# A change to a kernel

A Trainium2 kernel in raw Bass. Each change is traced through the code before it is run; then its result is given, and at the end why.

## The inputs

From the reference program:

~~~python
kernel_name = 'mk_gnn_ffn_d2_gnn_r16_f707b8'
~~~

The reference program's inputs, by name, type and shape:

~~~text
x: float32 [3125, 256]
src: int32 [100000]
dst: int32 [100000]
edge_attr_64: float32 [100000, 64]
L0_gnn_W1: float32 [320, 512]
L0_gnn_b1: float32 [512]
L0_gnn_W2: float32 [512, 256]
L0_gnn_b2: float32 [256]
L0_ffn_gate_w: float32 [256, 16]
L0_ffn_gate_b: float32 [16]
L0_ffn_w1: float32 [16, 256, 512]
L0_ffn_w2: float32 [16, 256, 512]
L0_ffn_w3: float32 [16, 512, 256]
L1_gnn_W: float32 [256, 256]
L1_gnn_b: float32 [256]
L1_ffn_attention_mask: float32 [8, 1, 1, 256]
L1_ffn_wr: float32 [256, 1]
L1_ffn_br: float32 [1]
L1_ffn_w1: float32 [256, 1024]
L1_ffn_b1: float32 [1024]
L1_ffn_w2: float32 [1024, 256]
L1_ffn_b2: float32 [256]
~~~

## The kernel

This version passes the check below. Parts that the changes do not touch are left out, as marked.

~~~python
from contextlib import ExitStack
import concourse.bass as bass
from concourse import mybir
ALU = mybir.AluOpType
ACT = mybir.ActivationFunctionType
AX = mybir.AxisListType
F32 = mybir.dt.float32
BF16 = mybir.dt.bfloat16
F16 = mybir.dt.float16
I32 = mybir.dt.int32
U32 = mybir.dt.uint32
N = 3125
NT = 25
D = 256
# ... lines 15 to 17 left out
EC = 784
# ... lines 19 to 23 left out
KT = 44
KR = 126
# ... lines 26 to 34 left out
HID = 512
# ... lines 36 to 38 left out
YS = 1024.0
KEEP = 1561
NR = 13
LNEPS = 1e-5
NW = 3
# ... lines 44 to 50 stand in the diff
SUM_AT, SQ_AT, XT_AT, PART_AT = 4, 20, 41, 47
NCS = EC // 8
OHS = ((0, 9), (9, 18), (18, NT))
G0 = 4
HB = 28600
SHIFTS = (27, 23, 19, 15, 11, 7, 3, 0)
GROUPS = [list(range(a, min(a + 4, NT))) for a in range(0, NT, 4)]
COMB = [list(range(a, min(a + 2, NT))) for a in range(0, NT, 2)]
NSY = 3
NYV = 8
# ... lines 61 to 77 stand in the diff
    def __init__(self, arena, at=0):
        self.arena, self.at = arena, at
    def __call__(self, shape, dt=F32):
        n = 1
        for s in shape:
            n *= s
        words = n if dt not in (BF16, F16) else (n + 1) // 2
        assert self.at + words <= HB, (self.at, words)
        v = self.arena[:, self.at:self.at + words]
        self.at += words
        if dt in (BF16, F16):
            v = v.bitcast(dt)[:, 0:n]
        elif dt != F32:
            v = v.bitcast(dt)
        if len(shape) == 2:
            v = v.rearrange("p (a b) -> p a b", b=shape[1])
        elif len(shape) == 3:
            v = v.rearrange("p (a b c) -> p a b c", b=shape[1], c=shape[2])
        return v
class Lane:
    def __init__(self, e):
        self.e, self.got, self.n, self.at = e, {}, {}, None
    def wait_ge(self, sem, val):
        if val > self.got.get(sem.name, 0):
            self.e.wait_ge(sem, val)
            self.got[sem.name] = val
    def done(self, ins, sem):
        ins.then_inc(sem, 1)
        self.n[sem.name] = self.n.get(sem.name, 0) + 1
        self.at = (sem, self.n[sem.name])
        return self.at
    def hold(self):
        if self.at:
            self.wait_ge(*self.at)
def bc(ap, axis, n):
    v = ap.unsqueeze(axis)
    shape = list(v.shape)
    shape[axis] = n
    return v.broadcast_to(shape)
def row(v):
# ... lines 118 to 129 stand in the diff
    return PART_AT + 4 * h // 3
def before_slot(i, q):
    return G0 + ((NB8 - G0) * (4 * i + q)) // (4 * NS)
def program(nc, x, src, dst, attr, gW1, gb1, gW2, gb2, gate_w, gate_b, ew1, ew2, ew3,
            cW, cb, amask, wr, br, fw1, fb1, fw2, fb2, out):
    ctx = ExitStack()
    with ctx:
        def sb(name, shape, dt=F32):
            return ctx.enter_context(nc.sbuf_tensor(name, shape, dt))
        def sem(name):
            return ctx.enter_context(nc.semaphore(name))
        def sems(name, n):
            return [sem(f"{name}{i}") for i in range(n)]
        PS = [ctx.enter_context(nc.psum_tensor(f"ps{i}", [128, 512], F32)) for i in range(8)]
        X = sb("X", [128, NT, D])
        XB = sb("XB", [128, NT, D])
        ident = sb("ident", [128, 128])
# ... lines 147 to 163 left out
        cWT = sb("cWT", [128, 2, D])
        cbr = sb("cbr", [128, D])
# ... lines 166 to 169 left out
        CB = sb("CB", [128, SLP], BF16)
        BB = sb("BB", [128, SLP], BF16)
        dinv = sb("dinv", [128, NT])
        st6 = sb("st6", [128, NT, 6])
        mv = sb("mv", [128, NT, 2])
        rs = sb("rs", [128, NT])
# ... lines 176 to 178 left out
        epsc = sb("epsc", [128, 1])
# ... lines 180 to 194 left out
        ones16 = sb("ones16", [128, 128], F16)
# ... lines 196 to 205 left out
        nod = sb("nod", [128, KT])
        spread = sb("spread", [128, KR])
        cnt42 = sb("cnt42", [128, KT])
        cnt128 = sb("cnt128", [128, NSB])
        yidx = sb("yidx", [128, KT], U32)
# ... lines 211 to 218 left out
        arena = sb("arena", [128, HB])
        xt_d = nc.dram_tensor("xt_scr", [NT * 128, D], F32).ap()
        y2_d = nc.dram_tensor("y2_scr", [NT * 256, D], F32).ap()
        a_d = nc.dram_tensor("a_scr", [SL * 75 * 128], F16).ap()
        xh_d = nc.dram_tensor("xh_scr", [NT * 128, D], F32).ap()
        x3_d = nc.dram_tensor("x3_scr", [NT * 128, D], F32).ap()
        y_d = nc.dram_tensor("y_scr", [NT * 128, 512], F16).ap()
# ... lines 226 to 228 left out
        ca = Cut(arena)
        azf = ca([D])
        srci, s1, s2 = (ca([EC], I32) for _ in range(3))
        flags = ca([5, SLP], F16)
# ... lines 233 to 237 left out
        assert ca.at <= D + 3 * EC + NT * 256
        ca = Cut(arena, D + 3 * EC + NT * 256)
# ... lines 240 to 243 left out
        sp2 = ca([KR])
# ... lines 245 to 249 left out
        Di = Cut(arena, ca.at)([GE], I32)
        Df = Cut(arena, ca.at + GE)([GE])
# ... lines 252 to 258 left out
        TOP = HB - 3 * SLP
        assert ca.at <= TOP
        io16j = Cut(arena, TOP)([SLP], F16)
        counts = Cut(arena, TOP + SLP // 2)([SLP])
        ca = Cut(arena, TOP)
# ... lines 264 to 268 left out
        ca = Cut(arena, 10240)
        cWn = ca([2, D])
        weights_at = ca.at
# ... lines 272 to 277 left out
        mlp_end = ca.at
        part = Cut(arena, D + 3 * EC)([NT * 256])
        assert D + 3 * EC + NT * 256 <= 10240
        def part_of(g, c):
            n = 128 * len(GROUPS[g])
            if c < 2:
                return part[:, 1024 * g + n * c:1024 * g + n * c + n]
            return XB[:, GROUPS[g][0]:GROUPS[g][-1] + 1, :].rearrange("p t d -> p (t d)")[:, n * (c - 2):n * (c - 1)]
        ca = Cut(arena, mlp_end)
# ... lines 287 to 300 left out
        assert ca.at <= TOP
        ca = Cut(arena, weights_at)
        W1 = ca([NW, 2, HID])
        W2 = ca([NW, 2, HID])
        yb = ca([4, D])
        ca2 = Cut(arena, ca.at)
        W3 = Cut(arena, 3072)([NW, 4, D])
        ca = Cut(arena)
# ... lines 309 to 311 left out
        hid = ca([2, HID])
        assert ca.at <= 3072
        ohs = Cut(arena, 3072)([NT, 128, 2], BF16)
        mov = Cut(arena, 3072 + NT * 128)([NT * 2, 64, 2], BF16)
        ca3 = Cut(arena, 3072 + NT * 256)
        ids1, ids2, ids3 = ca3([NS]), ca3([NS]), ca3([NS])
        assert ca3.at <= 10240
# ... lines 319 to 322 left out
        ohb = ca2([4 * OHR, 128, 2], BF16)
        ohb_end = ca2.at
        ohl = ca2([4 * 4, 128, 2], BF16)
        ohh = ca2([4 * 4, NT, 2], BF16)
        ev = Cut(arena, 6144)([NEV, 16, 128], F16)
# ... lines 328 to 337 stand in the diff
        wm = ca([NT])
        ca = Cut(arena)
        XT3 = ca([2, 2, 512])
        HT3 = ca([8, 512])
        xg = ca([NR, D])
# ... lines 343 to 347 left out
        cnt3 = ca([15])
# ... lines 349 to 367 left out
        assert ca.at <= KT * 256 + NT * 256
        ld_src, ld_w0, ld_w1, ld_f, ld_cw, ld_x = (sem("ld_" + n) for n in ("src", "w0", "w1", "f", "cw", "x"))
        st_dc, st_zero, st_cnt, ld_cnt, ld_D, ld_DS = (
            sem(n) for n in ("st_dc", "st_zero", "st_cnt", "ld_cnt", "ld_D", "ld_DS"))
# ... lines 372 to 375 left out
        st_xt = sem("st_xt")
        ld_e1, ld_e2, ld_e3 = sems("ld_e1_", NW), sems("ld_e2_", NW), sems("ld_e3_", NW)
        ld_xs = sems("ld_xs", 4)
        st_ys = sems("st_ys", 4)
        ld_g = sems("ld_g", RG)
        ld_ab = sems("ld_ab", NAB)
        st_x3, st_out, st_fin = sem("st_x3"), sem("st_out"), sem("st_fin")
# ... lines 383 to 401 stand in the diff
            eng.dma_start(Di[0:96, :], dst[0:96 * GE].rearrange("(p c) -> p c", c=GE)).then_inc(ld_D, 16)
            eng.dma_start(Di[96:NG - 1, :], row(dst[96 * GE:cut0])).then_inc(ld_D, 16)
            eng.dma_start(Di[NG - 1:NG, PADS:GE], row(dst[cut0:NE])).then_inc(ld_D, 16)
            e.wait_ge(v_pad, 1)
# ... lines 406 to 411 left out
            for k in range(NQ):
# ... lines 413 to 436 left out
                if k == 21:
                    e.wait_ge(a_once, A_CNT)
# ... lines 439 to 450 left out
                if k == 30:
                    eng.dma_start(cbr[:, :], row(cb).broadcast_to([128, D])).then_inc(ld_w1, 16)
# ... lines 453 to 463 left out
            for g in GROUPS:
                a, b = g[0], g[-1] + 1
                e.wait_ge(a_xh1, b)
                eng.dma_start(xt_d[a * 128:b * 128, :].rearrange("(t p) d -> p t d", p=128), XB[:, a:b, :]).then_inc(st_xt, 16)
            def expert_weights(i):
                s, m = i % NW, lane_slot(i)
                e.wait_ge(v_once, V_EI)
                e.wait_ge(v_once, V_SLOT)
# ... lines 472 to 491 left out
            def adjacency_out(m):
                n = min(16, SL - 16 * m)
                e.wait_ge(a_adj, 4 * m + n // 4)
                eng.dma_start(a_d[m * 16 * 75 * 128:(m * 16 + n) * 75 * 128].rearrange("(s p b) -> p s b", p=75, b=128),
                              ev[0:75, m % NEV, 0:n, :]).then_inc(st_A[m % NEV], 16)
            def adjacency(n, k):
                o = n * KT + k
                cols = len(PASSES[n]) * 128
# ... lines 500 to 502 left out
                if o + AB0 >= NAB:
                    e.wait_ge(p_adj, SL // 4)
                e.wait_ge(p_k, o - NAB + 1)
                eng.dma_start(ab[0:KR, (o + AB0) % NAB, 0:cols],
                              a_d.rearrange("(r c) -> r c", c=NT * 128)[k * KR:(k + 1) * KR,
                                                                      PASSES[n][0] * 128:PASSES[n][0] * 128 + cols]
                              ).then_inc(ld_ab[o % NAB], 16)
# ... lines 510 to 513 left out
            for i in range(NS + 1):
# ... lines 515 to 519 left out
                if i == NS - 2:
                    for k in range(NAB - AB0):
# ... lines 522 to 525 left out
            def pairs_in(g):
# ... lines 527 to 531 left out
                e.wait_ge(p_adj, SL // 4)
                if g >= RG:
                    e.wait_ge(v_c2, 2 * (COMB[g - RG][-1] + 1))
                for j in range(2):
                    eng.dma_start(gr[:, 2 * (g % RG):2 * (g % RG) + b - a, j * D:(j + 1) * D],
                                  y2_d[(j * NT + a) * 128:(j * NT + b) * 128, :].rearrange("(t p) d -> p t d", p=128)
                                  ).then_inc(ld_g[g % RG], 16)
            def y_out(g):
# ... lines 540 to 542 left out
                e.wait_ge(v_yl, b)
                eng.dma_start(y_d[a * 128:b * 128, :].rearrange("(t p) d -> p t d", p=128), yhl[:, a:b, :]).then_inc(st_y[g % NSY], 16)
            for g in range(RG):
                pairs_in(g)
            for g in range(len(COMB)):
                y_out(g)
                if g + RG < len(COMB):
                    pairs_in(g + RG)
                for k in (NAB - AB0 + 2 * g - 2, NAB - AB0 + 2 * g - 1):
                    if g:
                        adjacency(0, k)
            for n in range(len(PASSES)):
                for k in range(KT):
                    if n or k >= NAB - AB0 + 2 * len(COMB) - 2:
                        adjacency(n, k)
            e.wait_ge(st_x3, 16 * 2 * NP_)
            e.wait_ge(st_out, 16 * (NP_ + 2))
            e.wait_ge(st_fin, 16 * NR)
        def pool_program(eng):
            e = Lane(eng)
            def iota(ap, pattern, sem_, base=0, cm=0):
                eng.iota(ap, pattern=pattern, base=base, channel_multiplier=cm,
                         allow_small_or_imprecise_dtypes=True).then_inc(sem_, 1)
            eng.memset(neg1[:, :], -1).then_inc(g_iota, 1)
            iota(iop[:, :], [[0, 1]], g_iota, cm=1)
# ... lines 568 to 574 left out
            iota(nod[:, :], [[KR, KT]], g_iota, base=3, cm=1)
            iota(spread[:, :], [[1, KR]], g_iota, cm=-3)
# ... lines 577 to 589 left out
            e.wait_ge(v_once, V_IDX)
# ... lines 591 to 596 left out
            def tokens(i):
                m = lane_slot(i)
                e.wait_ge(v_once, V_IDS)
# ... lines 600 to 605 left out
            for i in range(NS):
# ... lines 607 to 609 left out
                e.wait_ge(v_yb, i + 1)
                eng.indirect_dma_start(
                    y2_d, bass.IndirectOffsetOnAxis(ap=tok_out[:, m:m + 1], axis=0), yb[:, i % 4, :], None,
                    bounds_check=NT * 256 - 1, oob_is_err=False).then_inc(st_ys[i % 4], 16)
            for k in range(KT):
                for g in range((y_rows(k) - 1) // 256 + 1):
                    e.wait_ge(st_y[g % NSY], 16 * (g // NSY + 1))
                e.wait_ge(p_k, k - NYV + 1)
                for i in range(NEV):
                    e.wait_ge(st_A[i], 16 * len(range(i, (SL + 15) // 16, NEV)))
                eng.indirect_dma_start(yv[0:KR, k, :], None, y_d[0:y_rows(k), :],
                                       bass.IndirectOffsetOnAxis(ap=yidx[0:KR, k:k + 1], axis=0)).then_inc(ld_yv[k % NYV], 16)
            def results(g):
                a, b = g[0], g[-1] + 1
                e.wait_ge(v_res, b)
                eng.dma_start(xh_d[a * 128:b * 128, :].rearrange("(t p) d -> p t d", p=128), XB[:, a:b, :]).then_inc(st_x3, 16)
                eng.dma_start(x3_d[a * 128:b * 128, :].rearrange("(t p) d -> p t d", p=128), X[:, a:b, :]).then_inc(st_x3, 16)
                f = min(b, NT - 1)
                if a < f:
                    eng.dma_start(out[a * 128:f * 128, :].rearrange("(t p) d -> p t d", p=128), X[:, a:f, :]).then_inc(st_out, 16)
                if b == NT:
                    for i, j in ((0, 48), (48, N - (NT - 1) * 128)):
                        eng.dma_start(out[(NT - 1) * 128 + i:(NT - 1) * 128 + j, :], X[i:j, NT - 1, :]).then_inc(st_out, 16)
            for pr in ALL_PAIRS:
                results(pr)
            def pull(r, into, frm, sem_):
                e.wait_ge(v_once, V_GID)
                e.wait_ge(st_x3, 16 * 2 * NP_)
                e.wait_ge(p_k, KT * len(PASSES))
                eng.indirect_dma_start(into[:, r, :], None, frm,
                                       bass.IndirectOffsetOnAxis(ap=gid[:, r:r + 1], axis=0)).then_inc(sem_, 16)
            def selected(r):
                pull(r, xg, xh_d, ld_xg[IN3[r]])
            def residual(r):
                pull(r, x3g, x3_d, ld_xs[IN3[r]])
            def result(r):
                e.wait_ge(v_y, r + 1)
                e.wait_ge(v_once, V_SID)
                e.wait_ge(st_out, 16 * (NP_ + 2))
                eng.indirect_dma_start(
                    out, bass.IndirectOffsetOnAxis(ap=sid[:, r:r + 1], axis=0), x3g[:, r, :], None,
                    bounds_check=N - 1, oob_is_err=False).then_inc(st_fin, 16)
            for r in range(5):
                selected(r)
            e.wait_ge(p_h3, 6)
            residual(0)
            for j in range(4):
                e.wait_ge(p_h3, 9 + 2 * j)
                selected(5 + j)
                e.wait_ge(p_h3, 10 + 2 * j)
# ... lines 660 to 664 left out
            for j in range(4):
                e.wait_ge(p_h3, 17 + 2 * j)
# ... lines 667 to 672 left out
        def scalar_program(eng):
# ... lines 674 to 678 left out
            def normalize(t, sem_):
                eng.activation(XB[:, t, :], X[:, t, :], ACT.Identity, bias=nm[:, t:t + 1],
                               scale=rs[:, t:t + 1]).then_inc(sem_, 1)
            def x_turned(t):
                e.wait_ge(p_xt, t + 1)
                eng.activation(XB[:, t, :], PS[7][:, 0:256], ACT.Identity).then_inc(a_xt, 1)
            def parts_out(*units):
                for u in units:
                    e.wait_ge(p_part, units[-1] + 1)
                    e.wait_ge(a_xt, GROUPS[u // 4][-1] + 1)
                    eng.activation(part_of(u // 4, u % 4), PS[u % 4][:, 0:128 * len(GROUPS[u // 4])], ACT.Identity).then_inc(a_part, 1)
            e.wait_ge(v_goff, 2)
            for m in range(NQ):
                if m == 13:
                    e.wait_ge(p_once, P_CNT)
                    for q in range(4):
                        ins = eng.activation(counts[0:1, 480 * q:480 * q + 480], PS[q][0:1, 0:480], ACT.Identity)
                    ins.then_inc(a_once, 1)
# ... lines 697 to 703 left out
                if m + 1 < NQ:
                    eng.activation(carry[:, m % 2, :], PS[4 + m % 3][:, 0:65], ACT.Identity,
                                   scale=keep[:, m + 1:m + 2]).then_inc(a_cry, 1)
                e.wait_ge(a_seg, m)
                eng.activation(agg[:, bass.ds(window, 1), :].rearrange("p a b -> p (a b)"), PS[4 + m % 3][:, 0:65],
                               ACT.Identity).then_inc(a_seg, 1)
                for t in range(2 * (m - SUM_AT), min(2 * (m - SUM_AT) + 2, NT)):
                    if t >= 0:
                        e.wait_ge(ld_x, 48)
                        eng.activation(XB[:, t, :], X[:, t, :], ACT.Identity, scale=1.0 / D,
                                       accum_out=mv[:, t, 0:1]).then_inc(a_sum, 1)
                for t in range(2 * (m - SQ_AT), min(2 * (m - SQ_AT) + 2, NT)):
                    if t >= 0:
                        e.wait_ge(v_once, V_NM0)
                        e.wait_ge(a_sum, t + 1)
                        eng.activation(XB[:, t, :], X[:, t, :], ACT.Square, bias=nm[:, t:t + 1],
                                       accum_out=mv[:, t, 1:2]).then_inc(a_sq, 1)
                if m == SQ_AT + 13:
                    e.wait_ge(a_sq, NT)
                    eng.activation(rs[:, :], mv[:, :, 1], ACT.Sqrt, bias=epsc[:, 0:1], scale=1.0 / D).then_inc(a_rs, 1)
                if XT_AT - 1 <= m < XT_AT - 1 + NT:
                    e.wait_ge(v_once, V_SHIFT0)
                    normalize(m - XT_AT + 1, a_xh0)
            def turned(gi):
                if gi < NGR:
# ... lines 729 to 732 left out
                    eng.activation(CT[0:64, gi % 2, 0:n], PS[7][0:64, 0:n], ACT.Identity).then_inc(a_ct, 1)
            def gate_in(gi, c):
                if 0 <= gi < NGR:
# ... lines 736 to 739 left out
                    eng.activation(XT1[:, c, 0:n], PS[c][:, 0:n], ACT.Identity).then_inc(a_xt1, 1)
            def relu(gi, c):
                if gi < NGR:
                    n = 128 * len(GROUPS[gi])
                    e.wait_ge(v_hp, 4 * gi + c + 1)
                    eng.activation(HT[:, gi % 2, c, 0:n], HT[:, gi % 2, c, 0:n], ACT.Relu,
                                   bias=b1g[:, c:c + 1]).then_inc(a_ht, 1)
            turned(0)
            for gi in range(NGR + 2):
# ... lines 749 to 755 left out
                if 0 < gi <= NGR:
# ... lines 757 to 759 left out
                    eng.activation(rs[:, a:b], mv[:, a:b, 1], ACT.Sqrt, bias=epsc[:, 0:1]).then_inc(a_rs, 1)
                    e.wait_ge(v_nm1, gi)
                    for t in g:
                        normalize(t, a_xh1)
            e.wait_ge(v_ex, 1)
            eng.activation(two_e[:, :, :], two_e[:, :, :], ACT.Exp).then_inc(a_once, 1)
# ... lines 766 to 768 left out
            eng.dma_start(f2, fw2.rearrange("(k p) n -> p k n", p=128)).then_inc(ld_f, 16)
            for h in range(2):
                to = (CB, BB)[h]
                for q in range(4):
                    n = min(512, SLP - 512 * q)
# ... lines 774 to 780 stand in the diff
                eng.activation(xT[:, i % 2, :], PS[4][:, 0:256], ACT.Identity).then_inc(a_xT, 1)
            def adjacency(first, end):
                for h in range(2 * first, 2 * end):
                    m = h // 4
                    e.wait_ge(p_adj, h + 1)
                    if m >= NEV:
                        e.wait_ge(st_A[m % NEV], 16 * (m // NEV))
                    eng.activation(ev[0:75, m % NEV, 4 * (h % 4):4 * (h % 4) + 4, :],
                                   PS[ABANK[h % 3]][0:75, :].rearrange("p (s b) -> p s b", b=128),
                                   ACT.Identity).then_inc(a_adj, 1)
            adjacency(0, G0)
            tokens_turned(0)
            for i in range(NS):
# ... lines 794 to 797 left out
                e.wait_ge(v_hid, i)
                eng.activation(hs, PS[0][:, :], ACT.Silu).then_inc(a_silu, 1)
                adjacency(before_slot(i, 1), before_slot(i + 1, 0))
            e.wait_ge(v_once, V_DEG)
            eng.activation(dinv[:, :], dinv[:, :], ACT.Sqrt).then_inc(a_once, 1)
            for gi, g in enumerate(COMB):
                a, b = g[0], g[-1] + 1
                e.wait_ge(v_ag2, b)
                eng.activation(rs[:, a:b], mv[:, a:b, 1], ACT.Sqrt, bias=epsc[:, 0:1]).then_inc(a_rs, 1)
                e.wait_ge(st_xt, 16 * NGR)
                e.wait_ge(v_nm2, gi + 1)
                for t in g:
                    normalize(t, a_xn)
                    e.wait_ge(a_xn, t + 1)
# ... lines 812 to 833 stand in the diff
                    e.wait_ge(p_xt3, 2 * gi + c + 1)
                    e.wait_ge(p_h3, 8 * (gi - 1))
                    e.wait_ge(p_k, KT * len(PASSES))
                    eng.activation(XT3[:, gi % 2, c, 0:n], PS[c][:, 0:n], ACT.Identity).then_inc(a_xt3, 1)
            selected_turned(0)
            for gi, g in enumerate(GROUPS3):
                n = 128 * len(g)
                for c in range(8):
                    e.wait_ge(p_h3, 8 * gi + c + 1)
                    if gi:
                        e.wait_ge(p_y3, GROUPS3[gi - 1][-1] + 1)
                    eng.activation(HT3[:, c, 0:n], PS[3 + c % 2][:, 0:n], ACT.Gelu_apprx_tanh,
                                   bias=fb1c[:, c:c + 1]).then_inc(a_h3, 1)
                if gi + 1 < len(GROUPS3):
                    selected_turned(gi + 1)
        def vector_program(eng):
            e = Lane(eng)
            def own(ins):
                e.done(ins, v_own)
            def stats(t, sem_):
# ... lines 854 to 856 left out
                e.done(eng.bn_aggr(mv[:, t, :], st6[:, t, :]), sem_)
            def shift(a, b, sem_):
                e.hold()
                own(eng.reciprocal(rs[:, a:b], rs[:, a:b]))
                e.hold()
                e.done(eng.scalar_tensor_tensor(nm[:, a:b], mv[:, a:b, 0], -1.0, rs[:, a:b], ALU.mult, ALU.mult), sem_)
# ... lines 863 to 867 left out
            own(eng.memset(epsc[:, :], LNEPS))
# ... lines 869 to 872 left out
            own(eng.tensor_scalar(ident[:, :], iof[:, :], iop[:, 0:1], None, ALU.is_equal))
# ... lines 874 to 885 left out
            e.done(eng.tensor_scalar(padc[:, :], iop[:, :], float(N - (NT - 1) * 128), None, ALU.is_ge), v_once)
# ... lines 887 to 891 left out
            e.done(eng.tensor_copy(Df[0:NG, :], Di[0:NG, :]), v_once)
# ... lines 893 to 909 left out
            def columns_one():
# ... lines 911 to 917 left out
                e.done(eng.tensor_scalar(cidx[:, :], cnt128[:, :], -1.0, None, ALU.add), v_once)
            def rows_of_y():
                e.wait_ge(p_once, P_ROW)
                own(eng.scalar_tensor_tensor(nod[0:KR, :], PS[2][0:KR, 0:KT], -3.0, nod[0:KR, :], ALU.mult, ALU.add))
                e.hold()
                e.done(eng.tensor_scalar(yidx[0:KR, :], nod[0:KR, :], float(NT * 128 - 1), None, ALU.min), v_once)
# ... lines 924 to 946 left out
            for k in range(0, NQ, 2):
# ... lines 948 to 963 left out
                if k == 36:
                    e.wait_ge(a_rs, 1)
# ... lines 966 to 991 left out
            for gi in range(NGR + 2):
# ... lines 993 to 997 left out
                if 0 < gi <= NGR:
# ... lines 999 to 1011 left out
                    e.wait_ge(a_rs, RS1 + gi)
# ... lines 1013 to 1077 left out
            for a, b in OHS:
                e.done(eng.tensor_tensor(ohs[:, a:b, :, :], bc(iob2[:, :, :], 1, b - a), bc(sv[:, 0, a:b, :], 2, 128), ALU.is_equal),
                       v_once)
# ... lines 1081 to 1090 left out
            e.done(eng.memset(newx[:, LANE0[2]:LANE0[2] + 1], 1), v_once)
# ... lines 1092 to 1100 left out
            e.done(eng.tensor_scalar(tok_in[:, :], ids3, -1.0, 0.0, ALU.add, ALU.max), v_once)
# ... lines 1102 to 1104 left out
            def onehots(g):
                e.wait_ge(a_cols, 8)
                e.wait_ge(p_adj, 2 * (g - OHR + 1))
                o = 4 * (g % OHR)
                cols = [c[:, 8 * g:8 * g + 8].rearrange("p (g r) -> p g r", r=2) for c in (CB, BB)]
                own(eng.tensor_tensor(ohc[:, o:o + 4, :, :], bc(iob2[:, 0:75, :], 1, 4), bc(cols[0], 2, 75), ALU.is_equal))
                e.done(eng.tensor_tensor(ohb[:, o:o + 4, :, :], bc(iob2[:, :, :], 1, 4), bc(cols[1], 2, 128), ALU.is_equal),
                       v_onehot)
# ... lines 1113 to 1127 left out
            e.wait_ge(a_once, A_EXP)
# ... lines 1129 to 1135 left out
            for i in range(NS + 1):
                if i < NS:
# ... lines 1138 to 1141 left out
                    e.done(eng.tensor_tensor(hid[:, i % 2, :], hs, PS[2][:, :], ALU.mult), v_hid)
                    make_until(before_slot(i + 1, 2))
                if i:
# ... lines 1145 to 1147 left out
                    e.done(eng.tensor_copy(yb[:, (i - 1) % 4, :], PS[6][:, 0:256]), v_yb)
# ... lines 1149 to 1152 left out
                if 2 * i == NCS + 2:
                    e.wait_ge(p_deg, NCS)
                    own(eng.tensor_copy(dinv[:, :], PS[3][:, 0:NT]))
                    e.hold()
                    e.done(eng.tensor_tensor(dinv[:, NT - 1:NT], dinv[:, NT - 1:NT], padc[:, :], ALU.add), v_once)
            e.wait_ge(a_once, A_DEG)
            e.done(eng.reciprocal(dinv[:, :], dinv[:, :]), v_once)
            for gi in range(len(COMB) + 1):
                if gi < len(COMB):
                    g = COMB[gi]
                    a, b = g[0], g[-1] + 1
                    e.wait_ge(ld_g[gi % RG], 32 * (gi // RG + 1))
                    for j in range(2):
                        if j:
                            e.wait_ge(v_c2, 2 * a + len(g))
                        for t in g:
                            e.done(eng.scalar_tensor_tensor(X[:, t, :], gr[:, 2 * (gi % RG) + t - a, 256 * j:256 * j + 256],
                                                            top[:, t, j:j + 1], X[:, t, :], ALU.mult, ALU.add), v_c2)
# ... lines 1171 to 1174 left out
                    for t in g:
                        e.done(eng.bn_aggr(mv[:, t, :], st6[:, t, :]), v_ag2)
                if gi:
                    for t in COMB[gi - 1]:
                        e.wait_ge(a_yh, t + 1)
                        e.done(eng.scalar_tensor_tensor(yhl[:, t, 256:512], XB[:, t, :], YS, yhl[:, t, 0:256],
                                                        ALU.mult, ALU.subtract), v_yl)
                if gi < len(COMB):
                    e.wait_ge(a_rs, RS2 + gi + 1)
                    own(eng.reciprocal(rs[:, a:b], rs[:, a:b]))
                    e.hold()
# ... lines 1186 to 1204 stand in the diff
                                                 op0=ALU.mult, op1=ALU.add, accum_out=wsum[:, t:t + 1]))
# ... lines 1206 to 1225 stand in the diff
            own(eng.tensor_copy(wm, wsum))
            own(eng.tensor_scalar(jk[:, 0:1], padc[:, :], -1.0, 1.0, ALU.mult, ALU.add))
            own(eng.tensor_scalar(jk[:, 1:2], padc[:, :], -3.0e38, None, ALU.mult))
            def pads_last(ap):
                e.hold()
# ... lines 1231 to 1236 left out
            e.done(eng.tensor_scalar(vv, wm, 0.0, 0.0, ALU.is_ge, ALU.add, accum_out=cnt3[:, 0:1]), v_cnt3)
            e.wait_ge(p_tot, 1)
# ... lines 1239 to 1243 left out
            own(eng.tensor_scalar(vv, wsum, one[:, 0:1], None, ALU.mult))
# ... lines 1245 to 1247 left out
            for r, sh in enumerate(SHIFTS):
# ... lines 1249 to 1254 left out
                e.done(eng.tensor_reduce(cnt3[:, 0:n], cmp3[:, 0:n, :], AX.X, ALU.add), v_cnt3)
                e.wait_ge(p_tot, r + 2)
# ... lines 1257 to 1268 left out
            e.done(eng.tensor_scalar(two[:, NT:2 * NT], wm, one[:, 4:5], None, ALU.is_equal), v_once)
# ... lines 1270 to 1300 left out
            e.done(eng.tensor_tensor(rid[:, :, NR:2 * NR], hi1, bc(iob25[:, :], 2, NR), ALU.mult), v_once)
# ... lines 1302 to 1306 left out
            e.done(eng.tensor_copy(gid, ids), v_once)
            own(eng.tensor_scalar(late[:, :], late[:, :], float(KEEP), 100000.0, ALU.is_ge, ALU.mult))
            e.hold()
            e.done(eng.tensor_tensor(sid, ids, late[:, :], ALU.add), v_once)
            for gi, g in enumerate(GROUPS3):
                for r in g:
                    e.wait_ge(ld_xg[gi], 16 * len(g))
                    e.hold()
                    own(eng.tensor_tensor_reduce(out=jk, in0=xg[:, r, :], in1=wrr[:, :], scale=1.0, scalar=0.0,
# ... lines 1316 to 1318 left out
                for r in g:
                    e.wait_ge(p_y3, r + 1)
# ... lines 1321 to 1326 left out
        def tensor_program(eng):
# ... lines 1328 to 1330 left out
            e.wait_ge(v_once, V_DF)
# ... lines 1332 to 1344 left out
            def x_turned(t):
# ... lines 1346 to 1348 left out
                eng.transpose(PS[7][:, 0:128], XB[:, t, 0:128], ident[:, :])
                eng.transpose(PS[7][:, 128:256], XB[:, t, 128:256], ident[:, :]).then_inc(p_xt, 1)
            def x_part(h):
                u, i = h // 2, h % 2
                g, c = GROUPS[u // 4], u % 4
                e.wait_ge(v_once, V_YIDX)
# ... lines 1355 to 1361 left out
            for m in range(NQ):
# ... lines 1363 to 1379 left out
                if m == 29:
                    e.wait_ge(v_once, V_IDX)
                    e.wait_ge(ld_cnt, 32)
                    e.wait_ge(a_once, A_CNT)
                    eng.matmul(PS[2][0:KR, 0:KT], spread[0:42, :], cnt42[0:42, :], start=True, stop=True).then_inc(p_once, 1)
# ... lines 1385 to 1389 left out
            def turn(bank, tiles, src_of, parts, sem_):
# ... lines 1391 to 1412 left out
            for gi in range(NGR + 2):
# ... lines 1414 to 1419 left out
                if 0 < gi <= NGR:
                    g, s = GROUPS[gi - 1], (gi - 1) % 2
                    for j, t in enumerate(g):
# ... lines 1423 to 1438 left out
                if 0 <= gi - 2 < NGR:
                    g = GROUPS[gi - 2]
                    e.wait_ge(v_lg, gi - 2)
                    for j, t in enumerate(g):
# ... lines 1443 to 1447 left out
            e.wait_ge(v_once, V_M)
            for b, lhs in ((1, onesb), (0, upto)):
                for k in range(2):
                    ins = eng.matmul(PS[b][:, 0:NX * NT], lhs[:, :], Mk[:, :, k], start=(k == 0), stop=(k == 1))
            ins.then_inc(p_once, 1)
            e.wait_ge(v_once, V_COLS)
            e.wait_ge(a_ht, 4 * NGR)
            e.wait_ge(v_x1, NT)
            for h in range(2):
                for q in range(4):
                    e.wait_ge(a_cols, 4 * h + q - 1)
                    for k in range(4 * q, min(4 * q + 4, NSB)):
                        ins = eng.transpose(PS[4 + q % 2][:, 128 * (k % 4):128 * (k % 4) + 128], (Cf, Bf)[h][:, k, :], ident[:, :])
                    ins.then_inc(p_cols, 1)
            e.wait_ge(ld_cw, 16)
            e.wait_ge(a_ct, NGR)
            for a in range(2):
                for b in range(2):
                    ins = eng.transpose(PS[7][:, b * 256 + a * 128:b * 256 + a * 128 + 128],
                                        cWn[:, a, b * 128:(b + 1) * 128], ident[:, :])
            ins.then_inc(p_once, 1)
            for q, (a, b) in enumerate(OHS):
                e.wait_ge(v_once, (V_SLOT, V_SLOT1, V_SLOT2)[q])
# ... lines 1471 to 1476 left out
            def tokens_turned(i):
# ... lines 1478 to 1480 left out
                eng.transpose(PS[4][:, 0:128], xsb[:, i % 4, 0:128], ident[:, :])
                eng.transpose(PS[4][:, 128:256], xsb[:, i % 4, 128:256], ident[:, :]).then_inc(p_xT, 1)
            def adjacency(first, end):
                for g in range(first, end):
                    e.wait_ge(a_once, A_CW)
                    e.wait_ge(v_onehot, g + 1)
                    for x_ in range(2):
# ... lines 1488 to 1493 left out
                        ins.then_inc(p_adj, 1)
# ... lines 1495 to 1504 left out
            for i in range(NS + 1):
                if i + 1 < NS:
                    tokens_turned(i + 1)
                if i < NS:
# ... lines 1509 to 1512 left out
                    e.wait_ge(v_hid, i - 1)
# ... lines 1514 to 1522 left out
                    e.wait_ge(v_hid, i)
# ... lines 1524 to 1530 left out
                if i:
                    u = i - 1
                    s, v = u % NW, 16 * (u // NW + 1)
                    e.wait_ge(v_hid, u + 1)
                    e.wait_ge(ld_e3[s], v)
                    e.wait_ge(v_yb, u)
                    for c in range(4):
                        ins = eng.matmul(PS[6][:, 0:256], hid[:, u % 2, c * 128:(c + 1) * 128], W3[:, s, c, :],
                                         start=(c == 0), stop=(c == 3))
# ... lines 1540 to 1563 stand in the diff
            e.wait_ge(v_yb, NS)
            for n, tiles in enumerate(PASSES):
                for k in range(KT):
# ... lines 1567 to 1596 stand in the diff
            e.wait_ge(v_once, V_TWO)
            eng.matmul(PS[5][:, 0:2 * NT], tri[:, :], two, start=True, stop=True)
            eng.matmul(PS[6][:, 0:2 * NT], ones[:, :], two, start=True, stop=True).then_inc(p_once, 1)
            e.wait_ge(v_once, V_RID)
            e.wait_ge(v_x3, NT)
            for t in range(NT):
                ins = eng.matmul(PS[2][:, 0:2 * NR], ohr[:, t // 4, :, t % 4], rid[:, t, :], start=(t == 0), stop=(t == NT - 1))
# ... lines 1604 to 1610 stand in the diff
                    for j, r in enumerate(g):
                        e.wait_ge(ld_xg[IN3[r]], 16 * len(GROUPS3[IN3[r]]))
                        ins = eng.transpose(PS[c][:, j * 128:(j + 1) * 128], xg[:, r, c * 128:(c + 1) * 128], ident[:, :])
                    ins.then_inc(p_xt3, 1)
            selected_turned(0)
            for gi, g in enumerate(GROUPS3):
                n, s = 128 * len(g), gi % 2
                for c in range(8):
                    z = PS[3 + c % 2]
                    e.wait_ge(a_h3, 8 * gi + c - 1)
                    for i in range(2):
                        e.wait_ge(a_xt3, 2 * gi + i + 1)
                        ins = eng.matmul(z[:, 0:n], f1[:, i, c * 128:(c + 1) * 128], XT3[:, s, i, 0:n], start=(i == 0), stop=(i == 1))
                    ins.then_inc(p_h3, 1)
                if gi == 0:
                    selected_turned(1)
                for j, r in enumerate(g):
# ... lines 1628 to 1631 left out
                    e.wait_ge(v_once, V_SID)
                    for c in range(8):
                        e.wait_ge(a_h3, 8 * gi + c + 1)
                        ins = eng.matmul(z, HT3[:, c, j * 128:(j + 1) * 128], f2[:, c, :], start=(c == 0), stop=(c == 7))
                    ins.then_inc(p_y3, 1)
# ... lines 1637 to 1646 left out
def kernel(**inputs):
# ... lines 1648 to 1657 left out
    for i, (shape, dtype) in enumerate(_OUTS):
# ... lines 1659 to 1662 left out
~~~

## The check

Each version is built for the chip and then run in the instruction-level simulator with its race detector on. The run must end, and the outputs must be finite and agree with the reference within bounds. A version can fail by a data race, a semaphore race, a deadlock, NaN or inf, wrong values, a read of memory that it has not written, or a refusal by the build. The simulator fills memory that was never written with NaN and refuses most reads of bytes that still belong to an earlier tile.

## Change 1, to the kernel above

~~~diff
--- before.py
+++ after.py
@@ -44,7 +44,7 @@
 LANE0 = (0, 22, 43)
 RG = 4
 NAB = 8
-AB0 = 2
+AB0 = 3
 NEV = 4
 OHR = 8
 ABANK = (5, 7, 1)
@@ -61,17 +61,23 @@
 GROUPS3 = [[0]] + [list(range(a, a + 4)) for a in range(1, NR, 4)]
 IN3 = [gi for gi, g in enumerate(GROUPS3) for _ in g]
 NGR = len(GROUPS)
-PASSES = [list(range(0, 10)), list(range(10, 19)), list(range(19, 25))]
+PASSES = [list(range(0, 12)), list(range(12, 20)), list(range(20, 25))]
 PAIRS = [[p[i:i + 2] for i in range(0, len(p), 2)] for p in PASSES]
 ALL_PAIRS = [pr for p in PAIRS for pr in p]
 NP_ = len(ALL_PAIRS)
-TBANK = [7] * 10 + [7, 0, 1]
-OBANK = [3] * 5 + [6] * 5 + [6, 2, 7]
+SETS = [[[0, 1, 2, 3], [4, 5, 6, 7], [8, 9, 10, 11]], [[12, 13, 14, 15], [16, 17, 18, 19]], [[20, 21, 22], [23, 24]]]
+ALL_SETS = [g for p in SETS for g in p]
+SET_OF = [u for u, g in enumerate(ALL_SETS) for _ in g]
+SBANK = [(0, 1), (2, 3), (4, 5), (6, 7), (0, 1), (4, 5), (2, 3)]
+SROOM = [0, 1, 2, 0, 1, 2, 0]
+OBANK = [2] * 12 + [6] * 8 + [0] * 5
+LOOP_AT = 36
+ABW = 128 * len(PASSES[0])
 RS1 = 1
 RS2 = RS1 + NGR
 RS3 = RS2 + len(COMB)
-(V_CST, V_DF, V_NM0, V_IDX, V_YIDX, V_SHIFT0, V_COLS, V_M, V_SLOT, V_SLOT1, V_SLOT2, V_EI, V_IDS, V_DEG, V_DINV, V_TWO, V_RID,
- V_GID, V_SID) = range(1, 20)
+(V_CST, V_DF, V_NM0, V_IDX, V_YIDX, V_SHIFT0, V_COLS, V_M, V_SLOT, V_SLOT1, V_SLOT2, V_EI, V_IDS, V_DEG, V_DINV, V_WSUM, V_TWO, V_RID,
+ V_GID, V_SID) = range(1, 21)
 P_STA, P_CNT, P_ROW, P_POS, P_CW, P_IDS, P_TWO, P_RID = range(1, 9)
 A_CNT, A_EXP, A_CW, A_DEG = range(1, 5)
 class Cut:
@@ -118,12 +124,8 @@
     return v.rearrange("(a n) -> a n", a=1)
 def lane_slot(i):
     return LANE0[i % NW] + i // NW
-def accumulator(n, i):
-    if n == 0:
-        return i // 2, i % 2
-    if n == 1:
-        return (5 + i // 2, i % 2) if i < 4 else ((i - 4) // 2, i % 2)
-    return 3 + i // 2, i % 2
+def sets_until(n):
+    return sum(len(p) for p in SETS[:n + 1])
 def y_rows(k):
     return min(KR * (k + 1), NT * 128)
 def part_slot(h):
@@ -328,10 +330,12 @@
         ca = Cut(arena)
         yv = ca([KT, 512], F16)
         yhl = ca([NT, 512], F16)
-        ab = Cut(arena, HB - NAB * 640)([NAB, 1280], F16)
-        assert HB - NAB * 640 + AB0 * 640 >= ohb_end
+        ab = Cut(arena, HB - NAB * ABW // 2)([NAB, ABW], F16)
+        assert HB - NAB * ABW // 2 + AB0 * ABW // 2 >= ohb_end
         gr = Cut(arena, ca.at)([RG * 2, 512])
-        CT2 = ca([2, 2, 256])
+        assert ca.at + RG * 2 * 512 <= HB - NAB * ABW // 2
+        AT = ca([3, 2, 512])
+        identY = ca([128])
         cz = ca([2, D])
         jk = ca([D])
         wsum = ca([NT])
@@ -383,19 +387,19 @@
         ld_xg = sems("ld_xg", len(GROUPS3))
         g_iota = sem("g_iota")
         (a_part, a_seg, a_cry, a_sum, a_sq, a_rs, a_xh0, a_xt, a_ct, a_ht, a_xh1, a_xt1, a_once, a_cols, a_xT, a_silu, a_adj,
-         a_xn, a_yh, a_ct2, a_xh3, a_xt3, a_h3, a_scl) = (sem("a_" + n) for n in (
+         a_xn, a_yh, a_set, a_xh3, a_xt3, a_h3) = (sem("a_" + n) for n in (
             "part", "seg", "cry", "sum", "sq", "rs", "xh0", "xt", "ct", "ht", "xh1", "xt1", "once", "cols", "xT", "silu", "adj",
-            "xn", "yh", "ct2", "xh3", "xt3", "h3", "scl"))
+            "xn", "yh", "set", "xh3", "xt3", "h3"))
         (v_own, v_once, v_pad, v_goff, v_cmp, v_drel, v_r1, v_oh, v_lo, v_agg, v_hp, v_ohl, v_x1, v_ag1, v_nm1, v_lg, v_ex,
-         v_hid, v_yb, v_onehot, v_c2, v_ag2, v_nm2, v_yl, v_ev, v_x3, v_ag3, v_nm3, v_res, v_cnt3,
+         v_hid, v_yb, v_onehot, v_c2, v_ag2, v_nm2, v_yl, v_set, v_x3, v_ag3, v_nm3, v_res, v_cnt3,
          v_y) = (sem("v_" + n) for n in (
             "own", "once", "pad", "goff", "cmp", "drel", "r1", "oh", "lo", "agg", "hp", "ohl", "x1", "ag1", "nm1", "lg", "ex",
-            "hid", "yb", "onehot", "c2", "ag2", "nm2", "yl", "ev", "x3", "ag3", "nm3", "res", "cnt3",
+            "hid", "yb", "onehot", "c2", "ag2", "nm2", "yl", "set", "x3", "ag3", "nm3", "res", "cnt3",
             "y"))
         (p_once, p_drel, p_seg, p_part, p_deg, p_xt, p_tp, p_hid, p_out, p_gt, p_gm, p_xT, p_h1, p_h2, p_y,
-         p_cols, p_adj, p_k, p_t3, p_conv, p_tot, p_xt3, p_h3, p_y3) = (sem("p_" + n) for n in (
+         p_cols, p_adj, p_k, p_conv, p_tot, p_xt3, p_h3, p_y3) = (sem("p_" + n) for n in (
             "once", "drel", "seg", "part", "deg", "xt", "tp", "hid", "out", "gt", "gm", "xT", "h1", "h2", "y",
-            "cols", "adj", "k", "t3", "conv", "tot", "xt3", "h3", "y3"))
+            "cols", "adj", "k", "conv", "tot", "xt3", "h3", "y3"))
         def sync_program(eng):
             e = Lane(eng)
             cut0 = (NG - 1) * GE
@@ -774,7 +778,7 @@
                     e.wait_ge(p_cols, 4 * h + q + 1)
                     eng.activation(to[:, 512 * q:512 * q + n], PS[4 + q % 2][:, 0:n], ACT.Identity).then_inc(a_cols, 1)
             e.wait_ge(p_once, P_CW)
-            eng.activation(cWT[:, :, :], PS[7][:, :].rearrange("p (a b) -> p a b", b=256), ACT.Identity).then_inc(a_once, 1)
+            eng.activation(cWT[:, :, :], PS[7][:, :].rearrange("p (a b) -> p a b", b=256), ACT.Identity, scale=1.0 / YS).then_inc(a_once, 1)
             def tokens_turned(i):
                 e.wait_ge(p_xT, i + 1)
                 e.wait_ge(p_h2, i - 1)
@@ -812,22 +816,23 @@
                     e.wait_ge(p_y, NS)
                     e.wait_ge(p_h2, NS)
                     eng.activation(yhl[:, t, 0:256], XB[:, t, :], ACT.Identity, scale=YS).then_inc(a_yh, 1)
-            for q, pr in enumerate(ALL_PAIRS):
-                a, b, n = pr[0], pr[-1] + 1, 128 * len(pr)
-                for t in pr:
-                    e.wait_ge(v_ev, t + 1)
-                    eng.activation(XB[:, t, :], XB[:, t, :], ACT.Identity, scale=dinv[:, t:t + 1]).then_inc(a_scl, 1)
-                e.wait_ge(p_t3, q + 1)
-                if q > 1:
-                    e.wait_ge(p_conv, ALL_PAIRS[q - 2][-1] + 1)
-                eng.activation(CT2[:, q % 2, :, 0:n], PS[TBANK[q]][:, :].rearrange("p (c n) -> p c n", c=2)[:, :, 0:n],
-                               ACT.Identity).then_inc(a_ct2, 1)
-                e.wait_ge(v_ag3, b)
-                eng.activation(rs[:, a:b], mv[:, a:b, 1], ACT.Sqrt, bias=epsc[:, 0:1]).then_inc(a_rs, 1)
-                e.wait_ge(v_nm3, q + 1)
-                e.wait_ge(a_ct2, q + 1)
-                for t in pr:
-                    normalize(t, a_xh3)
+            q = 0
+            for n in range(len(PASSES)):
+                e.wait_ge(p_k, KT * (n + 1))
+                for g in SETS[n]:
+                    u = SET_OF[g[0]]
+                    if u > 2:
+                        e.wait_ge(p_conv, ALL_SETS[u - 3][-1] + 1)
+                    eng.activation(AT[:, SROOM[u], 0, 0:128 * len(g)], PS[SBANK[u][0]][:, 0:128 * len(g)],
+                                   ACT.Identity).then_inc(a_set, 1)
+                for pr in PAIRS[n]:
+                    a, b = pr[0], pr[-1] + 1
+                    e.wait_ge(v_ag3, b)
+                    eng.activation(rs[:, a:b], mv[:, a:b, 1], ACT.Sqrt, bias=epsc[:, 0:1]).then_inc(a_rs, 1)
+                    e.wait_ge(v_nm3, q + 1)
+                    for t in pr:
+                        normalize(t, a_xh3)
+                    q += 1
             def selected_turned(gi):
                 n = 128 * len(GROUPS3[gi])
                 for c in range(2):
@@ -1186,19 +1191,27 @@
                     own(eng.tensor_tensor(rs[:, a:b], rs[:, a:b], dinv[:, a:b], ALU.mult))
                     e.hold()
                     e.done(eng.scalar_tensor_tensor(nm[:, a:b], mv[:, a:b, 0], -1.0, rs[:, a:b], ALU.mult, ALU.mult), v_nm2)
-            def conv_pair(q):
+            e.wait_ge(v_c2, 2 * NT)
+            e.hold()
+            own(eng.tensor_scalar(identY, ident[:, :], YS, None, ALU.mult))
+            e.hold()
+            e.done(eng.memset(wsum, 0.0), v_once)
+            def conv_sums(q):
                 pr = ALL_PAIRS[q]
                 e.wait_ge(ld_w1, 16 * 5)
-                e.wait_ge(p_conv, pr[-1] + 1)
                 for i, t in enumerate(pr):
-                    e.hold()
-                    own(eng.tensor_tensor(cz[:, i, :], PS[OBANK[q]][:, 256 * i:256 * i + 256], cbr[:, :], ALU.add))
+                    e.wait_ge(p_conv, t + 1)
+                    e.hold()
+                    own(eng.scalar_tensor_tensor(cz[:, i, :], PS[OBANK[t] + t % 2][:, 0:256], dinv[:, t:t + 1], cbr[:, :],
+                                                 ALU.mult, ALU.add))
                     e.hold()
                     e.done(eng.scalar_tensor_tensor(X[:, t, :], cz[:, i, :], 0.0, X[:, t, :], ALU.max, ALU.add), v_x3)
                     stats(t, v_ag3)
+            def conv_shift(q):
                 e.wait_ge(a_rs, RS3 + q + 1)
-                shift(pr[0], pr[-1] + 1, v_nm3)
-                for t in pr:
+                shift(ALL_PAIRS[q][0], ALL_PAIRS[q][-1] + 1, v_nm3)
+            def conv_weights(q):
+                for t in ALL_PAIRS[q]:
                     e.wait_ge(a_xh3, t + 1)
                     e.hold()
                     own(eng.tensor_tensor_reduce(out=jk, in0=XB[:, t, :], in1=wrr[:, :], scale=1.0, scalar=0.0,
@@ -1206,20 +1219,19 @@
                     e.done(eng.tensor_tensor(X[:, t, :], X[:, t, :], XB[:, t, :], ALU.add), v_res)
             q = 0
             for n in range(len(PASSES)):
-                if n:
-                    for _ in PAIRS[n - 1]:
-                        conv_pair(q)
-                        q += 1
                 e.wait_ge(p_k, KT * (n + 1))
-                e.hold()
-                for i, t in enumerate(PASSES[n]):
-                    b, h = accumulator(n, i)
-                    e.wait_ge(v_yl, t + 1)
-                    e.done(eng.scalar_tensor_tensor(XB[:, t, :], PS[b][:, 256 * h:256 * h + 256], 1.0 / YS, XB[:, t, :],
-                                                    ALU.mult, ALU.add), v_ev)
-            for _ in PAIRS[-1]:
-                conv_pair(q)
-                q += 1
+                for g in SETS[n]:
+                    u = SET_OF[g[0]]
+                    if u > 2:
+                        e.wait_ge(p_conv, ALL_SETS[u - 3][-1] + 1)
+                    e.done(eng.tensor_copy(AT[:, SROOM[u], 1, 0:128 * len(g)], PS[SBANK[u][1]][:, 0:128 * len(g)]), v_set)
+                for i in range(len(PAIRS[n])):
+                    conv_sums(q)
+                    if i:
+                        conv_weights(q - 1)
+                    conv_shift(q)
+                    q += 1
+                conv_weights(q - 1)
             e.hold()
             own(eng.tensor_scalar(wsum, wsum, brr[:, 0:1], None, ALU.add))
             e.hold()
@@ -1540,24 +1552,15 @@
                     ins.then_inc(p_y, 1)
                 if i < NS:
                     adjacency(before_slot(i, 3), before_slot(i, 4))
-            def conv_turn(q):
-                pr = ALL_PAIRS[q]
-                e.wait_ge(a_scl, pr[-1] + 1)
-                e.wait_ge(v_ev, PASSES[0 if q < 5 else 1 if q < 10 else 2][-1] + 1)
-                e.wait_ge(a_ct2, q)
-                for c in range(2):
-                    for j, t in enumerate(pr):
-                        ins = eng.transpose(PS[TBANK[q]][:, c * 256 + j * 128:c * 256 + (j + 1) * 128],
-                                            XB[:, t, c * 128:(c + 1) * 128], ident[:, :])
-                ins.then_inc(p_t3, 1)
             def conv_mm(q):
-                pr = ALL_PAIRS[q]
-                e.wait_ge(a_ct2, q + 1)
-                if q:
-                    e.wait_ge(v_x3, ALL_PAIRS[q - 1][-1] + 1)
-                for j, t in enumerate(pr):
+                for t in ALL_PAIRS[q]:
+                    u = SET_OF[t]
+                    o = t - ALL_SETS[u][0]
+                    e.wait_ge(a_set, u + 1)
+                    e.wait_ge(v_set, u + 1)
+                    e.wait_ge(v_x3, t - 1)
                     for c in range(2):
-                        ins = eng.matmul(PS[OBANK[q]][:, 256 * j:256 * j + 256], CT2[:, q % 2, c, j * 128:(j + 1) * 128],
+                        ins = eng.matmul(PS[OBANK[t] + t % 2][:, 0:256], AT[:, SROOM[u], c, o * 128:(o + 1) * 128],
                                          cWT[:, c, :], start=(c == 0), stop=(c == 1))
                     ins.then_inc(p_conv, 1)
             e.wait_ge(a_adj, SL // 4)
@@ -1567,30 +1570,38 @@
                     o = n * KT + k
                     e.wait_ge(ld_ab[o % NAB], 16 * (o // NAB + 1))
                     e.wait_ge(ld_yv[k % NYV], 16 * (k // NYV + 1))
-                    for i, t in enumerate(tiles):
-                        b, h = accumulator(n, i)
-                        if n == 1 and i > 3:
-                            e.wait_ge(v_ev, 6)
-                        if n == 2:
-                            e.wait_ge(v_x3, 10)
-                            e.wait_ge(v_ev, 10 if i < 4 else 12)
-                        z = PS[b][:, 256 * h:256 * h + 256]
-                        lhs = ab[0:KR, (o + AB0) % NAB, i * 128:(i + 1) * 128]
-                        eng.matmul(z, lhs, yv[0:KR, k, 0:256], start=(k == 0 and h == 0), stop=False)
-                        ins = eng.matmul(z, lhs, yv[0:KR, k, 256:512], start=False,
-                                         stop=(k == KT - 1 and (h == 1 or i == len(tiles) - 1)))
+                    for g in SETS[n]:
+                        u, w = SET_OF[g[0]], 128 * len(g)
+                        if u == 4:
+                            e.wait_ge(a_set, 3)
+                            e.wait_ge(v_set, 3)
+                        if u == 6:
+                            e.wait_ge(v_x3, 12)
+                        at = 128 * (g[0] - tiles[0])
+                        for c in range(2):
+                            for part in range(2):
+                                ins = eng.matmul(PS[SBANK[u][c]][:, 0:w],
+                                                 yv[0:KR, k, 256 * part + 128 * c:256 * part + 128 * c + 128],
+                                                 ab[0:KR, (o + AB0) % NAB, at:at + w], start=(k == 0 and part == 0),
+                                                 stop=(k == KT - 1 and part == 1))
                     ins.then_inc(p_k, 1)
-                    if n and k % 8 == 3 and k < KT - 4:
-                        conv_turn(5 * (n - 1) + k // 8)
-                    if n and k % 8 == 7 and k < KT - 4:
-                        conv_mm(5 * (n - 1) + k // 8)
-            for q in range(10, NP_):
-                conv_turn(q)
-                conv_mm(q)
+                    if k == LOOP_AT:
+                        e.wait_ge(v_once, V_WSUM)
+                        for t in tiles:
+                            u = SET_OF[t]
+                            e.wait_ge(a_xn, t + 1)
+                            for c in range(2):
+                                o_ = 128 * (t - ALL_SETS[u][0])
+                                eng.matmul(PS[SBANK[u][c]][:, o_:o_ + 128], XB[:, t, c * 128:(c + 1) * 128], identY,
+                                           start=False, stop=False)
+                    if n and k % 6 == 4 and k // 6 < len(PAIRS[n - 1]):
+                        conv_mm(sum(len(p) for p in PAIRS[:n - 1]) + k // 6)
+            for i in range(len(PAIRS[-1])):
+                conv_mm(NP_ - len(PAIRS[-1]) + i)
             def total(r):
                 n = 1 if r == 0 else 15 if r < 8 else 7
                 e.wait_ge(v_cnt3, r + 1)
-                e.wait_ge(v_ev, NT)
+                e.wait_ge(v_set, len(ALL_SETS))
                 eng.matmul(PS[5][:, 0:n], ones[:, :], cnt3[:, 0:n], start=True, stop=True).then_inc(p_tot, 1)
             for r in range(9):
                 total(r)
@@ -1604,7 +1615,7 @@
             ins.then_inc(p_once, 1)
             def selected_turned(gi):
                 g = GROUPS3[gi]
-                e.wait_ge(a_ct2, NP_)
+                e.wait_ge(v_x3, NT)
                 e.wait_ge(ld_f, 32)
                 e.wait_ge(a_xt3, 2 * gi)
                 for c in range(2):
~~~

### Trace

1. Hunks in order.
 - Constants: AB0 becomes 3. PASSES becomes 12/8/5 tiles. SETS, SBANK, SROOM, new OBANK, LOOP_AT=36 and ABW=1536 appear, and V_WSUM enters the v_once numbering.
 - `accumulator` goes and `sets_until` arrives, with no printed use.
 - Arena: `ab` is wider, CT2 is replaced by AT and `identY`.
 - Semaphores: ct2, scl, ev and t3 go; a_set and v_set arrive.
 - Scalar: cWT is scaled by 1/YS, and set copies replace scaling and CT2 copies.
 - Vector: `identY` and a wsum memset, then conv_sums, conv_shift and conv_weights.
 - Tensor: conv_turn goes, conv_mm reads AT, the adjacency product is produced transposed, and self-loop matmuls are added.
 - Totals wait v_set; selected_turned waits v_x3.

2. Arena words. yv is 44*256=11264 and yhl is 6400, so `ca` stands at 17664. `gr` takes 4096, to 21760. `ab` starts at 28600-6144=22456, so the new assert holds. Slot 3 starts at 22456+2304=24760; before, it was 23480+1280=24760, so the ohb_end assert has the same bound. AT takes 3072 (to 20736), identY 128 (20864), cz 512 (21376), jk 256 (21632), and wsum and wm end at 21682. All of it is below `ab`. The XT3 family is asserted to end by 17664, clear of AT.

3. Can early `ab` loads hit the expert buffers? Loads o=0..4 use slots 3..7, words 24760..28600, exactly the earlier range. From o=5, `if o + AB0 >= NAB: e.wait_ge(p_adj, SL // 4)` precedes slots 0..2. The extra words 22456..23480 lie below ohb_end; yb ends at 17920, and the one-hot operands behind it are finished at the full p_adj. Lines 319 to 322 are left out, so any other buffer there is unseen.

4. Do `gr`, AT, identY, cz and wsum, which share words, collide? Vector does `e.wait_ge(v_c2, 2 * NT)` before writing identY, and it had waited ld_g for every gr load. Scalar writes AT only after p_k 44. Tensor reaches p_k 44 past LOOP_AT, where it waits V_WSUM, which follows v_c2 50. That chain orders the AT writes behind the gr reads.

5. v_once count: the tuple has 20 names for range(1,21). V_DINV is the dinv reciprocal, next comes `e.done(eng.memset(wsum, 0.0), v_once)`, then V_TWO. The position agrees, and `e.hold()` before the memset makes identY complete by V_WSUM.

6. Shapes and algebra. The stationary operand is yv[0:126, 128 features], moving is ab[0:126, w≤512], output [128,w]: one bank, both fp16, K equal. For set 6, at=128*(23-20)=384, w=256, ending at 640=cols. The product is features by nodes, just what conv_mm needs as stationary AT. The self loop gives XB^T times YS. XB already holds dinv times the normalised value, since rs was multiplied by dinv. conv uses W/YS, then vector applies `dinv[:, t:t + 1]` and adds cbr. That equals the old dinv*(PS/YS+XB)*W+b.

7. Accumulation flags. The page "PSUM — Partial Sum Buffer" in the Trainium skill says a first matmul clears the bits of the whole bank on the quadrants it writes, so two open groups in one bank and quadrant that both start would spoil each other. Here each (set, c) owns a bank: pass 0 has 0..5, pass 1 has 6,7,0,1, pass 2 has 4,5,2,3. Start is set only at k=0, part=0. Loop matmuls at k=36 use start=False on columns whose bits k=0 set, so they add. The fp32 loop product joins fp16 products in fp32 PSUM.

8. Bank reuse at pass 0. Bank 5 is new there; its adjacency reads end at `e.wait_ge(a_adj, SL // 4)`. Banks 6 and 7 in pass 1 follow v_yb NS and the same a_adj wait.

9. Pass 1. At k=0 set 3 writes 6,7 freely; set 4 (banks 0,1) waits a_set 3 and v_set 3, so all six pass 0 banks are read out. conv_mm runs at k=4,10,16,22,28,34 for q=0..5 (k=40 gives 6, excluded), into banks 2 and 3. Tile 0 by itself asks only a_set 1 and v_set 1, suspicious numbers, but the set 4 wait stands earlier on the same queue. Tile t waits v_x3≥t-1, so tile t-2, same parity bank, has been consumed.

10. Pass 2. Set 5 writes 4,5, already released. Set 6 writes 2,3 after v_x3≥12, when tiles 0..11 have been read from there. conv_mm q=6..9 at k=4,10,16,22: tile 12 writes bank 6 after a_set 4 and v_set 4, which release banks 6 and 7. Tail q=10..12: tile 20 waits a_set 6, past set 4's release of bank 0 at 5; v_set 6 covers bank 1 likewise. A bank clash is not found.

11. AT rooms. u=3 reuses room 0 after p_conv 4, u=4 room 1 after 8, u=5 room 2 after 12, u=6 room 0 after 16. Both copiers have the wait, and these counts are reached in the preceding pass's conv_mm calls (12 in pass 1, 20 by k=22 of pass 2), so neither copier waits on a later tensor step.

12. Deadlock around scalar and vector. Vector does sums(0), shift(0), sums(1), weights(0), shift(1). sums(0) raises v_ag3 to 2, scalar raises a_rs, vector's shift gives v_nm3=1, scalar normalises, weights(0) finds a_xh3. q=0 is incremented alike on both sides, 13 times in all. Pass 1 on scalar starts after its pass 0 normalisations, fed by tensor at k≤34; p_k 88 then releases it.

13. Sync order. In the COMB loop, g=12 loads k=27,28 and the remainder starts at 5+26-2=29: no gap. k=2g+4 needs p_k 2g-3, hence y rows below group g, already sent. The k=36 stop waits on vector work that needs gr and y only, and sync issues all pairs_in and y_out without needing p_k above 21. No cycle.

14. XB lifetime. Loop matmuls read XB tiles of the current pass after a_xn. Scalar rewrites a tile only after p_k of its pass reaches 44, later than k=36 on a queue whose matmuls complete in program order. Vector's v_yl reads are ordered before too: v_yl, y_out, st_y, ld_yv, p_k. The removed v_yl wait is thereby replaced.

15. Later banks. Totals write PS[5] after v_set 7, past set 5's read. PS[2] in the rid step and PS[3], PS[4] in the head follow tile 23's a_set 7 and v_set 7. PS[0], PS[1] in selected_turned follow `e.wait_ge(v_x3, NT)`. PS[6] follows V_TWO, later than all conv reads. Lines 1628 to 1631, naming `z`, are left out.

16. Operand rules: the vector op takes one PSUM tensor, an SBUF scalar and SBUF cbr; AT copies are fp32 PSUM to SBUF. All are legal. Padding rows of tile 24 enter the real nodes' columns of the loop matmul times zeros; they were already normalised and stored as y, and their writer is not printed.

17. Weighing: no fault was reached. The riskiest new access is the AT write over the `gr` words with no direct wait, closed by the `e.wait_ge(v_once, V_WSUM)` at LOOP_AT. The residual risk lies in omitted buffers and rounding in the top-KEEP choice. The forecast is a pass.

Verdict before the run: it passes the check (chance of passing: 85 in 100).

### Result

The version deadlocked.

~~~text
DeadlockException: Deadlock detected!
simulate(): machine quiescent with 42 timeline(s) still parked — deadlock:
  core 0 I-13113: parked on SemWait { wait: SyncWait { sync_type: semaphore, id: 247, ant_name: Some("p_xt3"), wait_mode: sem_ge_imm, wait_value: Some(7), wait_reg: None }, receive_overhead_ns: 8 }
  core 0 I-16490: parked on SemWait { wait: SyncWait { sync_type: semaphore, id: 147, ant_name: Some("ld_xs2"), wait_mode: sem_ge_imm, wait_value: Some(320), wait_reg: None }, receive_overhead_ns: 11 }
  core 0 I-27968: parked on SemWait { wait: SyncWait { sync_type: semaphore, id: 171, ant_name: Some("ld_xg3"), wait_mode: sem_ge_imm, wait_value: Some(64), wait_reg: None }, receive_overhead_ns: 29 }
[cut]
~~~

## Trying a fix

Three of the 42 parked timelines are printed; the rest is cut. Scalar parks on `p_xt3` 7 in `selected_turned(3)`, whose tensor side waits for `ld_xg3` 64. The `ld_xs2` wait for 320 is likely vector's. All need further Pool pulls, and Pool likely stands inside `result`. That function and the sync tail wait for `st_out` at 16*(13+2) = 240. The old last pair was [23, 24], so `if a < f` held for it: 13 stores plus the two pieces of tile 24. The new `PASSES` line has 5 tiles in its last pass and ends with the pair [24]. There a = f = 24, no store is issued, and `st_out` stops at 16*(12+2) = 224. Both waits need the number of stores issued. Counting them keeps the new passes and adds no artificial store.

~~~diff
--- before.py
+++ after.py
@@ -66,4 +66,5 @@
 ALL_PAIRS = [pr for p in PAIRS for pr in p]
 NP_ = len(ALL_PAIRS)
+NOUT = sum(pr[0] < min(pr[-1] + 1, NT - 1) for pr in ALL_PAIRS) + 2
 SETS = [[[0, 1, 2, 3], [4, 5, 6, 7], [8, 9, 10, 11]], [[12, 13, 14, 15], [16, 17, 18, 19]], [[20, 21, 22], [23, 24]]]
 ALL_SETS = [g for p in SETS for g in p]
@@ -561,5 +562,5 @@
                         adjacency(n, k)
             e.wait_ge(st_x3, 16 * 2 * NP_)
-            e.wait_ge(st_out, 16 * (NP_ + 2))
+            e.wait_ge(st_out, 16 * NOUT)
             e.wait_ge(st_fin, 16 * NR)
         def pool_program(eng):
@@ -650,5 +651,5 @@
                 e.wait_ge(v_y, r + 1)
                 e.wait_ge(v_once, V_SID)
-                e.wait_ge(st_out, 16 * (NP_ + 2))
+                e.wait_ge(st_out, 16 * NOUT)
                 eng.indirect_dma_start(
                     out, bass.IndirectOffsetOnAxis(ap=sid[:, r:r + 1], axis=0), x3g[:, r, :], None,
~~~

`NOUT` is 14, so both waits ask for 224, which is exactly every store to `out`; the scatters in `result` still follow all of them. `NP_` stays 13, and `st_x3` still receives two increments of 16 per pair. No memory or bank moves. What remains is a fault hidden behind the deadlock: a left-out wait on `st_out`, a late race in the head, or rounding that changes the top-KEEP choice. These weigh little against a pass. Chance of passing: 91 in 100.

The patched version passed the check.

The run confirms that 224 is reached and that the change otherwise holds under the check; it does not show where Pool stood, which the try inferred from left-out lines, and the patched version was not run on a chip. The patch cures the fault, since both waits still cover each counted store, and it gives up nothing of the change. The two waits were patched together, so neither hunk is proven alone.

## Why change 1 failed

The rule comes from the code: a wait for a fixed count can end only if the increments issued reach that count. `results(g)` issues one store of whole tiles only `if a < f:`, with `f = min(b, NT - 1)`, so a pair that holds tile 24 alone adds none.

Before the change, the split 10/9/6 protected the lines: tile 23 shared the last pair, so each pair issued that store, and `NP_ + 2` happened to be the true total.

A chip would also hang, since the missing increment belongs to no instruction; not run there.

The trace in hindsight. No step visited `st_out`. Step 1 recorded the passes as 12/8/5, and step 12 counted 13 pairs in all, but only for the vector and scalar loops. The Pool loop over `ALL_PAIRS` was not recounted.

The printed code was enough: the condition in `results`, run by hand for the last pair, and set against the total in the two waits.

Step 13's "No cycle" covers only the early sync loops and stops before the three waits at the end of the sync program. The deadlock needs no cycle, only a threshold never reached. Step 17's "no fault was reached" therefore rested on an incomplete walk, and its forecast of a pass was false. The fault did not lie in the residual risk that it named, omitted buffers and rounding.

To carry over. When a change regroups tiles, recount every semaphore whose increments are issued per group, above all those under a condition, even in untouched code, running the last group by hand against each fixed total such as `NP_ + 2`. An unchanged number of groups does not keep the number of increments.
